# A change to a kernel

A Trainium2 kernel in Tile for eight cores. Each change is traced through the code before it is run; then its result is given, and at the end why.

## The inputs

From the reference program:

~~~python
kernel_name = 'mk_seq_preln_d1_jaxref_r4_e9fa6a'
~~~

The reference program's inputs, by name, type and shape, before any split over the cores:

~~~text
L0_attn_x: bfloat16 [2, 2048, 256]
L0_attn_Wq: bfloat16 [256, 256]
L0_attn_bq: bfloat16 [256]
L0_attn_Wk: bfloat16 [256, 256]
L0_attn_bk: bfloat16 [256]
L0_attn_Wv: bfloat16 [256, 256]
L0_attn_bv: bfloat16 [256]
L0_attn_Wo: bfloat16 [256, 256]
L0_attn_bo: bfloat16 [256]
L0_ffn_rW1: bfloat16 [256, 512]
L0_ffn_rb1: bfloat16 [512]
L0_ffn_rW2: bfloat16 [512, 4]
L0_ffn_rb2: bfloat16 [4]
L0_ffn_We1: bfloat16 [4, 256, 1024]
L0_ffn_be1: bfloat16 [4, 1024]
L0_ffn_We2: bfloat16 [4, 1024, 256]
L0_ffn_be2: bfloat16 [4, 256]
~~~

## The kernel

This version passes the check below. Lines that stand in the diff are not repeated here, as marked.

~~~python
# ... lines 1 to 3 stand in the diff
from concourse import mybir
from concourse.masks import make_identity
F32 = mybir.dt.float32
BF16 = mybir.dt.bfloat16
# ... lines 8 to 13 stand in the diff
HD = 16
E = 4
HID = 1024
RH = 512
# ... lines 18 to 24 stand in the diff
def _band_table():
    i = np.arange(S)
    d = i[:, None] - i[None, :]
    k = np.where(np.abs(d) <= 3, np.exp(-(d.astype(np.float32) ** 2) / np.float32(2.0 * 0.4**2)), 0.0).astype(np.float32)
    L = 0.4 * (k / (k.sum(axis=-1, keepdims=True) + 1e-10))
    tab = np.zeros((4, 128, 7, 128), np.float32)
    def blk(q0, k0):
        return L[q0:q0 + 128, k0:k0 + 128].T
    for r in range(4):
        q = 512 * r
        tab[r, :, 0] = blk(q, q)
        tab[r, :, 1] = blk(q + 128, q + 128)
        tab[r, :, 2] = blk(q + 384, q + 384)
        tab[r, :, 3] = blk(q + 128, q)
        tab[r, :, 4] = blk(q, q + 128)
        if r > 0:
            tab[r, :, 5] = blk(q, q - 128)
        if r < 3:
            tab[r, :, 6] = blk(q + 384, q + 512)
    return tab.astype(ml_dtypes.bfloat16)
# ... lines 45 to 346 stand in the diff
~~~

## The check

Each version is built for the chip and then run in the instruction-level simulator with its race detector on. The run must end, and the outputs must be finite and agree with the reference within bounds. A version can fail by a data race, a semaphore race, a deadlock, NaN or inf, wrong values, a read of memory that it has not written, or a refusal by the build. The simulator fills memory that was never written with NaN and refuses most reads of bytes that still belong to an earlier tile. Tile gives a tile its slot at its first write; tiles of one tag take their slots in the order in which the code first writes them, while other ready work may be reordered; a deadlock over slots is found when the kernel is built.

## Change 1, to the kernel above

~~~diff
--- before.py
+++ after.py
@@ -1,3 +1,4 @@
+import contextlib
 import numpy as np
 import ml_dtypes
 import concourse.bass as bass
@@ -8,6 +9,7 @@
 ACT = mybir.ActivationFunctionType
 ALU = mybir.AluOpType
 AX = mybir.AxisListType
+ENG = mybir.EngineType
 S = 2048
 D = 256
 H = 16
@@ -18,7 +20,7 @@
 TQ = 512
 NKT = S // 128
 EPS = 1e-5
-SHIFT_COEF = 3.6
+SHIFT_COEF = 3.5
 CHUNKS = ((0, 256), (256, 256))
 def input_shard_spec():
     return {"L0_attn_x": ("core_a", None, None)}
@@ -45,302 +47,530 @@
 def kernel(tc, ins, outs):
     nc = tc.nc
     out = outs[0]
-    x_in = ins["L0_attn_x"]
-    xf = x_in.rearrange("b s d -> (b s) d")
+    of = out.rearrange("b s d -> (b s) d")
+    xf = ins["L0_attn_x"].rearrange("b s d -> (b s) d")
     band_dram = nc.inline_tensor(_band_table(), name="band_table")
-    ssel = np.zeros((128, 2, 16), np.float32)
+    hs = np.zeros((128, 33), np.float32)
     for c in range(2):
         for p in range(128):
-            ssel[p, c, c * 8 + p // 16] = SHIFT_COEF**2 / 16.0
-    hsel_dram = nc.inline_tensor(ssel, name="head_sel")
-    onesrow = np.zeros((128, 1), np.float32)
-    onesrow[16::32] = 1.0
-    ones_dram = nc.inline_tensor(onesrow, name="ones_rows")
-    r = nc.sync.snap(nc.sync.partition_id() % 4)
-    offs = [nc.sync.snap(((r + j) % 4) * 512, min_val=0, max_val=1536) for j in range(4)]
-    nc.scalar.preload_act_table_set("natural_log_exp_and_others")
-    import contextlib
+            hs[p, c * 16 + c * 8 + p // 16] = SHIFT_COEF**2 / 16.0
+    hs[16::32, 32] = 1.0
+    cst_dram = nc.inline_tensor(hs, name="consts")
     with contextlib.ExitStack() as ctx:
         const = ctx.enter_context(tc.tile_pool(name="const", bufs=1))
         big = ctx.enter_context(tc.tile_pool(name="big", bufs=1))
         work = ctx.enter_context(tc.tile_pool(name="work", bufs=2))
-        epool = ctx.enter_context(tc.tile_pool(name="epool", bufs=4))
-        hpool = ctx.enter_context(tc.tile_pool(name="hpool", bufs=2))
+        epool = ctx.enter_context(tc.tile_pool(name="epool", bufs=6))
         small = ctx.enter_context(tc.tile_pool(name="small", bufs=4))
         ps_s = ctx.enter_context(tc.tile_pool(name="ps_s", bufs=2, space=bass.MemoryType.PSUM))
         ps_a = ctx.enter_context(tc.tile_pool(name="ps_a", bufs=2, space=bass.MemoryType.PSUM))
         ps_m = ctx.enter_context(tc.tile_pool(name="ps_m", bufs=2, space=bass.MemoryType.PSUM))
+        ctx.enter_context(tc.manual_schedule(engines={ENG.PE, ENG.Activation, ENG.DVE}))
+        def mtile(shape, dt, name):
+            return ps_m.tile(shape, dt, name=name, tag="m")
+        nc.scalar.preload_act_table_set("natural_log_exp_and_others")
+        r = nc.sync.snap(nc.sync.partition_id() % 4)
+        offs = [nc.sync.snap(((r + j) % 4) * 512, min_val=0, max_val=1536) for j in range(4)]
         xt = []
         for j in range(4):
             t = big.tile([128, 4, D], BF16, name=f"x{j}")
             nc.sync.dma_start(out=t[:], in_=xf[bass.ds(offs[j], 512), :].rearrange("(t p) d -> p t d", p=128))
             xt.append(t)
         wnat = {}
-        for nm in ("Wk", "Wq", "Wv", "Wo"):
+        def wload(nm):
             t = const.tile([128, 2, D], BF16, name=nm)
             nc.scalar.dma_start(out=t[:], in_=ins["L0_attn_" + nm].rearrange("(c p) i -> p c i", p=128))
             wnat[nm] = t
-        hsel = const.tile([128, 2, 16], F32, name="hsel")
-        nc.gpsimd.dma_start(out=hsel[:], in_=hsel_dram[:])
-        onecol = const.tile([128, 1], F32, name="onecol")
-        nc.gpsimd.dma_start(out=onecol[:], in_=ones_dram[:])
+        cst = const.tile([128, 33], F32, name="cst")
         def bcast(name, src, n):
             t = const.tile([128, n], BF16, name=name)
-            nc.gpsimd.dma_start(out=t[:], in_=src.partition_broadcast(128))
+            nc.scalar.dma_start(out=t[:], in_=src.partition_broadcast(128))
             return t
+        wload("Wk")
+        wload("Wq")
+        nc.scalar.dma_start(out=cst[:], in_=cst_dram[:])
         bq_bc = bcast("bq_bc", ins["L0_attn_bq"][:], D)
+        wload("Wv")
         bv_bc = bcast("bv_bc", ins["L0_attn_bv"][:], D)
-        bo_bc = bcast("bo_bc", ins["L0_attn_bo"][:], D)
-        rb2_bc = bcast("rb2_bc", ins["L0_ffn_rb2"][:], E)
+        wload("Wo")
         band = const.tile([128, 7, 128], BF16, name="band")
         nc.sync.dma_start(out=band[:], in_=band_dram[bass.ds(r, 1)].rearrange("r p m k -> p (r m) k"))
+        bo_bc = const.tile([128, D], BF16, name="bo_bc")
+        nc.sync.dma_start(out=bo_bc[:], in_=ins["L0_attn_bo"][:].partition_broadcast(128))
+        rb2_bc = const.tile([128, E], BF16, name="rb2_bc")
+        nc.sync.dma_start(out=rb2_bc[:], in_=ins["L0_ffn_rb2"][:].partition_broadcast(128))
         brow = const.tile([36, 128], BF16, name="brow")
-        nc.gpsimd.dma_start(out=brow[0:32, :], in_=ins["L0_ffn_be1"].rearrange("e (c p) -> (e c) p", p=128))
-        nc.gpsimd.dma_start(out=brow[32:36, :], in_=ins["L0_ffn_rb1"].rearrange("(c p) -> c p", p=128))
+        nc.sync.dma_start(out=brow[0:32, :], in_=ins["L0_ffn_be1"].rearrange("e (c p) -> (e c) p", p=128))
+        nc.sync.dma_start(out=brow[32:36, :], in_=ins["L0_ffn_rb1"].rearrange("(c p) -> c p", p=128))
         be2 = const.tile([E, D], BF16, name="be2")
-        nc.gpsimd.dma_start(out=be2[:], in_=ins["L0_ffn_be2"][:])
+        nc.sync.dma_start(out=be2[:], in_=ins["L0_ffn_be2"][:])
         rw1 = const.tile([128, 2, RH], BF16, name="rw1")
         nc.sync.dma_start(out=rw1[:], in_=ins["L0_ffn_rW1"].rearrange("(c p) h -> p c h", p=128))
         rw2 = const.tile([128, 4, E], BF16, name="rw2")
-        nc.gpsimd.dma_start(out=rw2[:], in_=ins["L0_ffn_rW2"].rearrange("(c p) e -> p c e", p=128))
+        nc.sync.dma_start(out=rw2[:], in_=ins["L0_ffn_rW2"].rearrange("(c p) e -> p c e", p=128))
         we1 = const.tile([128, E, 2, HID], BF16, name="we1")
         we2 = const.tile([128, E, 8, D], BF16, name="we2")
         for e in range(E):
             nc.sync.dma_start(out=we1[:, e], in_=ins["L0_ffn_We1"][e].rearrange("(c p) h -> p c h", p=128))
+        for e in range(E):
             nc.sync.dma_start(out=we2[:, e], in_=ins["L0_ffn_We2"][e].rearrange("(c p) d -> p c d", p=128))
         ident = const.tile([128, 128], BF16, name="ident")
         make_identity(nc, ident[:])
+        identf = const.tile([128, 128], F32, name="identf")
         epsc = const.tile([128, 1], F32, name="epsc")
         nc.vector.memset(epsc[:], EPS)
         tinyc = const.tile([128, 1], F32, name="tinyc")
         nc.vector.memset(tinyc[:], 1e-12)
-        kT = big.tile([128, 4, S], BF16, name="kT")
-        qT = big.tile([128, 4, TQ], BF16, name="qT")
-        vx = big.tile([128, NKT, H, HD + 1], BF16, name="vx")
-        nc.gpsimd.memset(vx[:, :, :, HD:HD + 1], 1.0)
+        wkT = const.tile([128, 2, H, 32], BF16, name="wkT")
+        nc.vector.memset(wkT[:].rearrange("p c h d -> p (c h d)").bitcast(F32), 0.0)
         qx = big.tile([128, 4, H, 32], BF16, name="qx")
-        nc.gpsimd.memset(qx[:], 0.0)
+        nc.vector.memset(qx[:].rearrange("p c h d -> p (c h d)").bitcast(F32), 0.0)
+        vx = big.tile([128, NKT, H, 32], BF16, name="vx")
+        for j in range(4):
+            nc.gpsimd.memset(vx[:, 4 * j:4 * j + 4, :, HD:32], 1.0)
+        kT = [[big.tile([128, 512], BF16, name=f"kT{g}_{j}") for j in range(4)] for g in range(4)]
+        qT = [big.tile([128, TQ], BF16, name=f"qT{g}") for g in range(4)]
+        xT = [big.tile([128, 2, 512], BF16, name=f"xT{j}") for j in range(4)]
+        lvT = [big.tile([128, TQ], BF16, name=f"lvT{g}") for g in range(4)]
+        xb = big.tile([128, 4, D], F32, name="xb")
+        wkT_ones = cst[:, 32:33]
+        wk2 = work.tile([128, 2, D], BF16, name="wk2")
+        wk2s = const.tile([128, 2], F32, name="wk2s")
+        for c in range(2):
+            nc.scalar.activation(wk2[:, c, :], wnat["Wk"][:, c, :], ACT.Square, accum_out=wk2s[:, c:c + 1])
         def wt(nm):
-            ps = ps_m.tile([128, 2, D], BF16, name="pwt", tag="m")
+            ps = mtile([128, 2, D], BF16, "pwt")
             for co in range(2):
                 for ci in range(2):
                     nc.tensor.transpose(ps[:, ci, 128 * co:128 * co + 128], wnat[nm][:, co, 128 * ci:128 * ci + 128], ident[:])
             return ps
-        wkT = const.tile([128, 2, H, 32], BF16, name="wkT")
-        nc.gpsimd.memset(wkT[:], 0.0)
-        ps = wt("Wk")
-        nc.vector.tensor_copy(wkT[:, :, :, 0:HD], ps[:].rearrange("p c (h d) -> p c h d", h=H))
-        def wplain(nm):
-            ps = wt(nm)
+        def wplain(nm, ps):
             t = const.tile([128, 2, D], BF16, name=nm + "T")
             nc.vector.tensor_copy(t[:], ps[:])
             return t
-        wqT = wplain("Wq")
-        wk2 = work.tile([128, 2, D], F32, name="wk2")
-        nc.gpsimd.tensor_mul(wk2[:], wnat["Wk"][:], wnat["Wk"][:])
-        wk2s = const.tile([128, 2], F32, name="wk2s")
-        nc.vector.reduce_sum(wk2s[:], wk2[:], axis=AX.X)
-        k2ps = ps_m.tile([128, H], F32, name="k2ps", tag="m")
+        ps = wt("Wk")
+        nc.vector.tensor_copy(wkT[:, :, :, 0:HD], ps[:].rearrange("p c (h d) -> p c h d", h=H))
+        wqT = wplain("Wq", wt("Wq"))
+        k2ps = mtile([128, H], F32, "k2ps")
         for c in range(2):
-            nc.tensor.matmul(k2ps[:], wk2s[:, c:c + 1].to_broadcast([128, 128]), hsel[:, c, :], start=(c == 0), stop=(c == 1))
-        k2 = const.tile([128, H], F32, name="k2")
-        nc.vector.tensor_copy(k2[:], k2ps[:])
+            nc.tensor.matmul(k2ps[:], wk2s[:, c:c + 1].to_broadcast([128, 128]), cst[:, 16 * c:16 * c + 16], start=(c == 0), stop=(c == 1))
+        ncoef = const.tile([128, H], F32, name="ncoef")
+        nc.scalar.activation(ncoef[:], k2ps[:], ACT.Ln, bias=tinyc[:])
+        nc.scalar.activation(ncoef[:], ncoef[:], ACT.Exp, scale=0.5)
         def ln_stats(src, n, nm):
             st = small.tile([128, n, 6], F32, name=nm + "st")
             mv = small.tile([128, n, 2], F32, name=nm + "mv")
             for t in range(n):
                 nc.vector.bn_stats(st[:, t, :], src[:, t, :])
+                if t % 2 == 1:
+                    yield
+            for t in range(n):
                 nc.vector.bn_aggr(mv[:, t, :], st[:, t, :])
             rs = small.tile([128, n], F32, name=nm + "rs")
             nc.scalar.activation(rs[:], mv[:, :, 1], ACT.Ln, bias=epsc[:])
             nc.scalar.activation(rs[:], rs[:], ACT.Exp, scale=-0.5)
             return mv, rs
-        def ln_apply(dst, src, mv, rs, n):
-            for t in range(n):
-                nc.vector.tensor_scalar(dst[:, t, :], src[:, t, :], mv[:, t, 0:1], rs[:, t:t + 1], op0=ALU.subtract, op1=ALU.mult)
-        wvT = None
-        for j in range(4):
-            mv, rs = ln_stats(xt[j], 4, "ln1")
+        def run(gen):
+            while True:
+                try:
+                    next(gen)
+                except StopIteration as s:
+                    return s.value
+        done = set()
+        def prep_x(j):
+            mv, rs = yield from ln_stats(xt[j], 4, "ln1")
+            yield
             xn = work.tile([128, 4, D], BF16, name="xn")
-            ln_apply(xn, xt[j], mv, rs, 4)
-            pt = ps_m.tile([128, 2, 512], BF16, name="pxt", tag="m")
+            if j == 0:
+                for t in range(4):
+                    nc.vector.tensor_scalar(xn[:, t, :], xt[j][:, t, :], mv[:, t, 0:1], rs[:, t:t + 1], op0=ALU.subtract, op1=ALU.mult)
+            else:
+                nmr = small.tile([128, 4], F32, name="nmr")
+                nc.vector.scalar_tensor_tensor(nmr[:], mv[:, :, 0], -1.0, rs[:], op0=ALU.mult, op1=ALU.mult)
+                for t in range(4):
+                    nc.gpsimd.tensor_scalar(xn[:, t, :], xt[j][:, t, :], rs[:, t:t + 1], nmr[:, t:t + 1], op0=ALU.mult, op1=ALU.add)
+                yield
+                yield
+            pt = mtile([128, 2, 512], BF16, "pxt")
+            for t in range(4):
+                for c in range(2):
+                    nc.tensor.transpose(pt[:, c, 128 * t:128 * t + 128], xn[:, t, 128 * c:128 * c + 128], ident[:])
+                if j > 0 and t % 2 == 1:
+                    yield
+            if j == 0:
+                nc.scalar.copy(xT[j][:, 0, :], pt[:, 0, :])
+                nc.vector.tensor_copy(xT[j][:, 1, :], pt[:, 1, :])
+            else:
+                nc.vector.tensor_copy(xT[j][:], pt[:])
+            yield
+        def prep_k(j, g):
+            ps = mtile([128, 512], F32, "pk")
             for c in range(2):
-                for t in range(4):
-                    nc.tensor.transpose(pt[:, c, 128 * t:128 * t + 128], xn[:, t, 128 * c:128 * c + 128], ident[:])
-            xT = work.tile([128, 2, 512], BF16, name="xT")
-            nc.scalar.copy(xT[:], pt[:])
-            if j == 0:
-                for tp in range(2):
-                    ps = ps_m.tile([128, 2, D], F32, name="pq", tag="m")
-                    for tt in range(2):
-                        for c in range(2):
-                            nc.tensor.matmul(ps[:, tt, :], xT[:, c, 128 * (2 * tp + tt):128 * (2 * tp + tt) + 128], wqT[:, c, :], start=(c == 0), stop=(c == 1))
-                    nc.vector.tensor_add(
-                        qx[:, 2 * tp:2 * tp + 2, :, 0:HD],
-                        ps[:].rearrange("p t (h d) -> p t h d", h=H),
-                        bq_bc[:].rearrange("p (o h d) -> p o h d", o=1, h=H).to_broadcast([128, 2, H, HD]))
-                q2 = work.tile([128, 4, H, HD], F32, name="q2")
-                nc.vector.tensor_mul(q2[:], qx[:, :, :, 0:HD], qx[:, :, :, 0:HD])
-                qs = small.tile([128, 4, H], F32, name="qs")
-                nc.vector.reduce_sum(qs[:], q2[:], axis=AX.X)
-                nc.vector.tensor_mul(qs[:], qs[:], k2[:].rearrange("p (o h) -> p o h", o=1).to_broadcast([128, 4, H]))
-                nc.scalar.activation(qs[:], qs[:], ACT.Ln, bias=tinyc[:])
-                nc.scalar.activation(qs[:], qs[:], ACT.Exp, scale=0.5)
-                nc.vector.tensor_scalar_mul(qx[:, :, :, HD], qs[:], -1.0)
-                for g in range(4):
-                    ps = ps_m.tile([128, 512], BF16, name="pqT", tag="m")
-                    for t in range(4):
-                        nc.tensor.transpose(ps[:, 128 * t:128 * t + 128], qx[:, t, 4 * g:4 * g + 4, :].rearrange("p h d -> p (h d)"), ident[:])
-                    nc.vector.tensor_copy(qT[:, g, :], ps[:])
-            for g in range(4):
-                ps = ps_m.tile([128, 512], F32, name="pk", tag="m")
-                for c in range(2):
-                    nc.tensor.matmul(ps[:], wkT[:, c, 4 * g:4 * g + 4, :].rearrange("p h d -> p (h d)"), xT[:, c, :], start=(c == 0), stop=(c == 1))
-                nc.vector.tensor_scalar_add(kT[:, g, 512 * j:512 * j + 512], ps[:], onecol[:])
-            if wvT is None:
-                wvT = wplain("Wv")
+                nc.tensor.matmul(ps[:], wkT[:, c, 4 * g:4 * g + 4, :].rearrange("p h d -> p (h d)"), xT[j][:, c, :], start=(c == 0), stop=(c == 1))
+            if j == 0 and g == 0:
+                nc.scalar.activation(kT[g][j][:], ps[:], ACT.Identity, bias=wkT_ones)
+            else:
+                nc.vector.tensor_scalar_add(kT[g][j][:], ps[:], wkT_ones)
+            done.add(("k", j, g))
+            yield
+        wvT_box = []
+        def prep_wv():
+            wvT_box.append(wplain("Wv", wt("Wv")))
+            yield
+        def prep_v(j):
+            wvT = wvT_box[0]
             for tp in range(2):
-                ps = ps_m.tile([128, 2, D], F32, name="pv", tag="m")
+                ps = mtile([128, 2, D], F32, "pv")
                 for tt in range(2):
                     for c in range(2):
-                        nc.tensor.matmul(ps[:, tt, :], xT[:, c, 128 * (2 * tp + tt):128 * (2 * tp + tt) + 128], wvT[:, c, :], start=(c == 0), stop=(c == 1))
+                        t = 2 * tp + tt
+                        nc.tensor.matmul(ps[:, tt, :], xT[j][:, c, 128 * t:128 * t + 128], wvT[:, c, :], start=(c == 0), stop=(c == 1))
                 nc.vector.tensor_add(
                     vx[:, 4 * j + 2 * tp:4 * j + 2 * tp + 2, :, 0:HD],
                     ps[:].rearrange("p t (h d) -> p t h d", h=H),
                     bv_bc[:].rearrange("p (o h d) -> p o h d", o=1, h=H).to_broadcast([128, 2, H, HD]))
-        woT = wplain("Wo")
-        pb = ps_m.tile([128, 36], BF16, name="pb", tag="m")
-        nc.tensor.transpose(pb[:], brow[:], ident[0:36, 0:36])
+                yield
+            done.add(("v", j))
+        def prep_q():
+            for tp in range(2):
+                ps = mtile([128, 2, D], F32, "pq")
+                for tt in range(2):
+                    for c in range(2):
+                        t = 2 * tp + tt
+                        nc.tensor.matmul(ps[:, tt, :], xT[0][:, c, 128 * t:128 * t + 128], wqT[:, c, :], start=(c == 0), stop=(c == 1))
+                nc.vector.tensor_add(
+                    qx[:, 2 * tp:2 * tp + 2, :, 0:HD],
+                    ps[:].rearrange("p t (h d) -> p t h d", h=H),
+                    bq_bc[:].rearrange("p (o h d) -> p o h d", o=1, h=H).to_broadcast([128, 2, H, HD]))
+        def prep_shift(h0, h1):
+            n = h1 - h0
+            q2 = work.tile([128, 4, n, HD], BF16, name="q2")
+            nc.vector.tensor_mul(q2[:], qx[:, :, h0:h1, 0:HD], qx[:, :, h0:h1, 0:HD])
+            yield
+            qs = small.tile([128, 4, n], F32, name="qs")
+            nc.vector.reduce_sum(qs[:], q2[:], axis=AX.X)
+            nc.scalar.activation(qs[:], qs[:], ACT.Ln, bias=tinyc[:])
+            nc.scalar.activation(qs[:], qs[:], ACT.Exp, scale=0.5)
+            yield
+            nc.vector.scalar_tensor_tensor(
+                qx[:, :, h0:h1, HD], qs[:], -1.0,
+                ncoef[:, h0:h1].rearrange("p (o h) -> p o h", o=1).to_broadcast([128, 4, n]),
+                op0=ALU.mult, op1=ALU.mult)
+            yield
+        def prep_qT(g):
+            ps = mtile([128, 512], BF16, "pqT")
+            for t in range(4):
+                nc.tensor.transpose(ps[:, 128 * t:128 * t + 128], qx[:, t, 4 * g:4 * g + 4, :].rearrange("p h d -> p (h d)"), ident[:])
+            nc.vector.tensor_copy(qT[g][:], ps[:])
+            done.add(("q", g))
+            yield
+        woT = const.tile([128, 4, D], BF16, name="woT")
+        def prep_wo():
+            wop = work.tile([128, 2, H, 32], BF16, name="wop", bufs=1)
+            nc.gpsimd.memset(wop[:], 0.0)
+            nc.gpsimd.tensor_copy(wop[:, :, :, 0:HD], wnat["Wo"][:].rearrange("p c (h d) -> p c h d", h=H))
+            yield
+            ps = mtile([128, 4, D], BF16, "pwo")
+            for g in range(4):
+                for co in range(2):
+                    nc.tensor.transpose(ps[:, g, 128 * co:128 * co + 128], wop[:, co, 4 * g:4 * g + 4, :].rearrange("p h d -> p (h d)"), ident[:])
+            nc.vector.tensor_copy(woT[:], ps[:])
+            done.add("wo")
+            yield
         bcol = const.tile([128, 36], F32, name="bcol")
-        nc.vector.tensor_copy(bcol[:], pb[:])
-        lv = big.tile([128, 4, D], F32, name="lv")
-        for t in range(4):
-            ps = ps_m.tile([128, H, HD], F32, name="plv", tag="m")
-            own = (0, 1, 1, 2)[t]
-            prev = ((NKT - 1, 5) if t == 0 else (t - 1, 3))
-            nxt = ((4, 6) if t == 3 else (t + 1, 4))
-            for n, (kt, m) in enumerate((prev, (t, own), nxt)):
-                nc.tensor.matmul(ps[:], band[:, m, :], vx[:, kt, :, 0:HD], start=(n == 0), stop=(n == 2))
-            nc.vector.tensor_copy(lv[:, t, :].rearrange("p (h d) -> p h d", h=H), ps[:])
-        xb = big.tile([128, 4, D], F32, name="xb")
-        for t in range(4):
-            nc.gpsimd.tensor_add(xb[:, t, :], xt[0][:, t, :], bo_bc[:])
-        every = big.tile([128, 8, 4, D], BF16, name="every")
-        mine = big.tile([128, 4, D], BF16, name="mine")
-        x1 = big.tile([128, 4, D], F32, name="x1")
-        for q0, W in CHUNKS:
+        def prep_misc():
+            pb = mtile([128, 36], BF16, "pb")
+            nc.tensor.transpose(pb[:], brow[:], ident[0:36, 0:36])
+            nc.vector.tensor_copy(bcol[:], pb[:])
+            nc.gpsimd.tensor_copy(identf[:], ident[:])
+            yield
+            for t in range(4):
+                nc.gpsimd.tensor_add(xb[:, t, :], xt[0][:, t, :], bo_bc[:])
+            done.add("misc")
+            yield
+        def prep_lv(g):
+            ps = mtile([128, 512], F32, "plv")
+            for t in range(4):
+                own = (0, 1, 1, 2)[t]
+                prev = ((NKT - 1, 5) if t == 0 else (t - 1, 3))
+                nxt = ((4, 6) if t == 3 else (t + 1, 4))
+                for n, (kt, m) in enumerate((prev, (t, own), nxt)):
+                    nc.tensor.matmul(ps[:, 128 * t:128 * t + 128], vx[:, kt, 4 * g:4 * g + 4, :].rearrange("p h d -> p (h d)"), band[:, m, :], start=(n == 0), stop=(n == 2))
+                if t % 2 == 1:
+                    yield
+            nc.vector.tensor_copy(lvT[g][:], ps[:])
+            done.add(("lv", g))
+            yield
+        side = []
+        def pump(n):
+            while n > 0 and side:
+                gen = side.pop(0)
+                try:
+                    next(gen)
+                    side.insert(0, gen)
+                    n -= 1
+                except StopIteration:
+                    pass
+        def require(tag):
+            while tag not in done:
+                assert side, tag
+                pump(1)
+        every = [big.tile([128, 8, w // 128, D], BF16, name=f"every{ci}") for ci, (_, w) in enumerate(CHUNKS)]
+        mine = [big.tile([128, w // 128, D], BF16, name=f"mine{ci}") for ci, (_, w) in enumerate(CHUNKS)]
+        run(prep_x(0))
+        prep_q()
+        run(prep_shift(0, 4))
+        run(prep_k(0, 0))
+        run(prep_qT(0))
+        side.append(prep_wv())
+        side.append(prep_v(0))
+        for j in range(1, 4):
+            side.append(prep_x(j))
+            side.append(prep_k(j, 0))
+            side.append(prep_v(j))
+        side.append(prep_shift(4, 16))
+        for g in range(1, 4):
+            side.append(prep_qT(g))
+            for j in range(4):
+                side.append(prep_k(j, g))
+        for g in range(4):
+            side.append(prep_lv(g))
+        side.append(prep_misc())
+        side.append(prep_wo())
+        attnT = {}
+        def post_group(ci, g, acc, W, q0):
+            zb = small.tile([128, W], F32, name="zb")
+            nc.vector.stream_shuffle(zb[:], acc[:], [HD] * 32)
+            rz = small.tile([128, W], F32, name="rz")
+            nc.vector.reciprocal(rz[:], zb[:])
+            yield
+            require(("lv", g))
+            t1 = small.tile([128, W], BF16, name="at1")
+            nc.vector.scalar_tensor_tensor(t1[:], acc[:], 0.6, rz[:], op0=ALU.mult, op1=ALU.mult)
+            nc.vector.tensor_add(attnT[ci][:, g, :], t1[:], lvT[g][:, q0:q0 + W])
+            done.add(("attn", ci, g))
+            yield
+        def attention(ci, rate, burst=None, burst_at=None):
+            q0, W = CHUNKS[ci]
+            KU = 512 // W
+            NB = NKT // KU
+            attnT[ci] = big.tile([128, 4, W], BF16, name=f"attnT{ci}")
+            units = [(g, kb) for g in range(4) for kb in range(NB)]
+            stiles = {}
+            etiles = {}
+            accs = {}
+            def qk(g, kb, hp):
+                s = ps_s.tile([128, 2, KU, W], F32, name="s", tag="s")
+                for ku in range(KU):
+                    kt = kb * KU + ku
+                    j, o = kt // 4, 128 * (kt % 4)
+                    for hh in range(2):
+                        row = 32 * (2 * hp + hh)
+                        nc.tensor.matmul(s[:, hh, ku, :], kT[g][j][row:row + HD + 1, o:o + 128], qT[g][row:row + HD + 1, q0:q0 + W], start=True, stop=True)
+                stiles[g, kb, hp] = s
+            def ex(g, kb, hp):
+                ee = epool.tile([128, 2, KU, W], BF16, name="ee")
+                nc.scalar.activation(ee[:], stiles.pop((g, kb, hp))[:], ACT.Exp, scale=0.25)
+                etiles[g, kb, hp] = ee
+            def pv(g, kb):
+                if kb == 0:
+                    accs[g] = ps_a.tile([128, W], F32, name="acc", tag="a")
+                acc = accs[g]
+                ee = [etiles.pop((g, kb, hp)) for hp in range(2)]
+                for ku in range(KU):
+                    kt = kb * KU + ku
+                    for i in range(4):
+                        nc.tensor.matmul(acc[32 * i:32 * i + 32, :], vx[:, kt, 4 * g + i, :], ee[i // 2][:, i % 2, ku, :], start=(kt == 0), stop=(kt == NKT - 1))
+                if kb == NB - 1:
+                    side.insert(0, post_group(ci, g, acc, W, q0))
+            def need(u):
+                g, kb = u
+                require(("q", g))
+                for ku in range(KU):
+                    require(("k", (kb * KU + ku) // 4, g))
+            need(units[0])
+            for hp in range(2):
+                qk(*units[0], hp)
+            for n, u in enumerate(units):
+                if burst is not None and n == burst_at:
+                    burst()
+                nu = units[n + 1] if n + 1 < len(units) else None
+                if nu:
+                    need(nu)
+                for hp in range(2):
+                    ex(*u, hp)
+                    if nu:
+                        qk(*nu, hp)
+                    pump(rate[hp])
+                for ku in range(KU):
+                    require(("v", (u[1] * KU + ku) // 4))
+                pv(*u)
+        x1 = [big.tile([128, w // 128, D], F32, name=f"x1_{ci}") for ci, (_, w) in enumerate(CHUNKS)]
+        ffn = {}
+        def mid(ci):
+            q0, W = CHUNKS[ci]
             nq = W // 128
             t0 = q0 // 128
-            KU = 512 // W
-            attn = work.tile([128, nq, D], BF16, name="attn")
-            for g in range(4):
-                acc = ps_a.tile([128, nq, 4, HD + 1], F32, name="acc", tag="a")
-                first = True
-                for kb in range(NKT // KU):
-                    for hp in range(2):
-                        s = ps_s.tile([128, 2, KU, W], F32, name="s", tag="s")
-                        for ku in range(KU):
-                            for hh in range(2):
-                                row = 32 * (2 * hp + hh)
-                                kt = kb * KU + ku
-                                nc.tensor.matmul(s[:, hh, ku, :], kT[row:row + HD + 1, g, 128 * kt:128 * kt + 128], qT[row:row + HD + 1, g, q0:q0 + W], start=True, stop=True)
-                        ee = epool.tile([128, 2, KU, W], BF16, name="ee")
-                        nc.scalar.activation(ee[:], s[:], ACT.Exp, scale=0.25)
-                        for hh in range(2):
-                            for ku in range(KU):
-                                for t in range(nq):
-                                    kt = kb * KU + ku
-                                    h = 2 * hp + hh
-                                    nc.tensor.matmul(acc[:, t, h, :], ee[:, hh, ku, 128 * t:128 * t + 128], vx[:, kt, 4 * g + h, :], start=first, stop=(kt == NKT - 1), skip_group_check=True)
-                                    first = False
-                rz = small.tile([128, nq, 4], F32, name="rz")
-                nc.vector.reciprocal(rz[:], acc[:, :, :, HD])
-                nc.vector.tensor_scalar_mul(rz[:], rz[:], 0.6)
-                tmp = small.tile([128, nq, 4, HD], F32, name="atmp")
-                nc.vector.tensor_mul(tmp[:], acc[:, :, :, 0:HD], rz[:].rearrange("p t (h o) -> p t h o", o=1).to_broadcast([128, nq, 4, HD]))
-                nc.vector.tensor_add(attn[:, :, 64 * g:64 * g + 64], tmp[:].rearrange("p t h d -> p t (h d)"), lv[:, t0:t0 + nq, 64 * g:64 * g + 64])
-            pt = ps_m.tile([128, 2, W], BF16, name="paT", tag="m")
-            for c in range(2):
-                for t in range(nq):
-                    nc.tensor.transpose(pt[:, c, 128 * t:128 * t + 128], attn[:, t, 128 * c:128 * c + 128], ident[:])
-            aT = work.tile([128, 2, W], BF16, name="aT")
-            nc.vector.tensor_copy(aT[:], pt[:])
-            for t in range(nq):
-                ps = ps_m.tile([128, D], F32, name="po", tag="m")
+            for t in range(nq):
+                ps = mtile([128, D], F32, "po")
+                for g in range(4):
+                    nc.tensor.matmul(ps[:], attnT[ci][:, g, 128 * t:128 * t + 128], woT[:, g, :], start=(g == 0), stop=(g == 3))
+                nc.vector.tensor_add(x1[ci][:, t, :], ps[:], xb[:, t0 + t, :])
+                yield
+            mv, rs = yield from ln_stats(x1[ci], nq, "ln2")
+            yield
+            xn2 = work.tile([128, nq, D], F32, name="xn2")
+            pt = mtile([128, 2, W], F32, "pxT2")
+            for t in range(nq):
+                nc.vector.tensor_scalar(xn2[:, t, :], x1[ci][:, t, :], mv[:, t, 0:1], rs[:, t:t + 1], op0=ALU.subtract, op1=ALU.mult)
+            yield
+            for t in range(nq):
                 for c in range(2):
-                    nc.tensor.matmul(ps[:], aT[:, c, 128 * t:128 * t + 128], woT[:, c, :], start=(c == 0), stop=(c == 1))
-                nc.vector.tensor_add(x1[:, t0 + t, :], ps[:], xb[:, t0 + t, :])
-            x1c = x1[:, t0:t0 + nq, :]
-            mv, rs = ln_stats(x1c, nq, "ln2")
-            xn2 = work.tile([128, nq, D], BF16, name="xn2")
-            ln_apply(xn2, x1c, mv, rs, nq)
-            pt = ps_m.tile([128, 2, W], BF16, name="pxT2", tag="m")
-            for c in range(2):
-                for t in range(nq):
-                    nc.tensor.transpose(pt[:, c, 128 * t:128 * t + 128], xn2[:, t, 128 * c:128 * c + 128], ident[:])
-            xT2 = work.tile([128, 2, W], BF16, name="xT2")
-            nc.vector.tensor_copy(xT2[:], pt[:])
-            rh = work.tile([128, 4, W], BF16, name="rh")
-            for c4 in range(4):
-                ps = ps_m.tile([128, W], F32, name="prh", tag="m")
-                for c in range(2):
-                    nc.tensor.matmul(ps[:], rw1[:, c, 128 * c4:128 * c4 + 128], xT2[:, c, :], start=(c == 0), stop=(c == 1))
-                nc.scalar.activation(rh[:, c4, :], ps[:], ACT.Gelu, bias=bcol[:, 32 + c4:33 + c4])
+                    nc.tensor.transpose(pt[:, c, 128 * t:128 * t + 128], xn2[:, t, 128 * c:128 * c + 128], identf[:])
+            xh = work.tile([128, 2, W], BF16, name="xh")
+            nc.vector.tensor_copy(xh[:], pt[:])
+            xl = work.tile([128, 2, W], BF16, name="xl")
+            nc.vector.tensor_sub(xl[:], pt[:], xh[:])
+            ffn[ci] = (xh, xl)
+            done.add(("mid", ci))
+            yield
+        def router_gelu(ci):
+            q0, W = CHUNKS[ci]
+            xh, xl = ffn[ci]
+            rhf = work.tile([128, 4, W], F32, name="rhf", bufs=1)
+            for cp in range(2):
+                s = ps_s.tile([128, 2, W], F32, name="srh", tag="s")
+                for cc in range(2):
+                    c4 = 2 * cp + cc
+                    n = 0
+                    for xx in (xh, xl):
+                        for c in range(2):
+                            nc.tensor.matmul(s[:, cc, :], rw1[:, c, 128 * c4:128 * c4 + 128], xx[:, c, :], start=(n == 0), stop=(n == 3))
+                            n += 1
+                for cc in range(2):
+                    c4 = 2 * cp + cc
+                    nc.scalar.activation(rhf[:, c4, :], s[:, cc, :], ACT.Gelu, bias=bcol[:, 32 + c4:33 + c4])
+            rh = work.tile([128, 4, W], BF16, name="rh", bufs=1)
+            nc.vector.tensor_copy(rh[:], rhf[:])
+            rl = work.tile([128, 4, W], BF16, name="rl", bufs=1)
+            nc.vector.tensor_sub(rl[:], rhf[:], rh[:])
+            return rh, rl
+        def router_logits(ci, rh, rl):
+            q0, W = CHUNKS[ci]
+            nq = W // 128
+            lg = small.tile([128, nq, 8], F32, name="lg")
+            nc.vector.memset(lg[:, :, E:8], -3.0e38)
+            m8 = small.tile([128, nq, 8], F32, name="m8")
+            mask = small.tile([128, nq, E], F32, name="mask")
+            nd = small.tile([128, nq, E], F32, name="nd")
+            ps = mtile([128, nq, E], F32, "plg")
+            for t in range(nq):
+                n = 0
+                for rr in (rh, rl):
+                    for c4 in range(4):
+                        nc.tensor.matmul(ps[:, t, :], rr[:, c4, 128 * t:128 * t + 128], rw2[:, c4, :], start=(n == 0), stop=(n == 7))
+                        n += 1
+            nc.vector.tensor_add(lg[:, :, 0:E], ps[:], rb2_bc[:].rearrange("p (o e) -> p o e", o=1).to_broadcast([128, nq, E]))
+            for t in range(nq):
+                nc.vector.max(m8[:, t, :], lg[:, t, :])
+                nc.vector.tensor_scalar(nd[:, t, :], lg[:, t, 0:E], m8[:, t, 0:1], -0.5, op0=ALU.subtract, op1=ALU.mult)
+            th = small.tile([128, nq, E], F32, name="th")
+            nc.scalar.activation(th[:], nd[:], ACT.Tanh)
+            for t in range(nq):
+                nc.vector.tensor_copy(m8[:, t, 2:8], lg[:, t, E:E + 1].to_broadcast([128, 6]))
+                lr = small.tile([128, 8], F32, name="lr")
+                nc.vector.match_replace(lr[:], m8[:, t, :], lg[:, t, :], -3.2e38)
+                nc.vector.tensor_scalar(mask[:, t, :], lr[:, 0:E], -3.1e38, None, op0=ALU.is_le)
+            return th, mask
+        cws = {}
+        def router_weights(ci, th, mask):
+            q0, W = CHUNKS[ci]
+            nq = W // 128
             cw = small.tile([128, nq, E], F32, name="cw")
+            den = small.tile([128, nq, E], F32, name="den")
+            nc.vector.tensor_scalar_add(den[:], th[:], 1.0)
+            nc.vector.reciprocal(den[:], den[:])
+            nc.vector.tensor_scalar(th[:], th[:], -1.0, 1.0, op0=ALU.mult, op1=ALU.add)
+            nc.vector.tensor_mul(th[:], th[:], den[:])
+            sm = small.tile([128, nq], F32, name="sm")
+            nc.vector.reduce_sum(sm[:], th[:], axis=AX.X)
+            nc.vector.reciprocal(sm[:], sm[:])
+            for t in range(nq):
+                nc.vector.scalar_tensor_tensor(cw[:, t, :], th[:, t, :], sm[:, t:t + 1], mask[:, t, :], op0=ALU.mult, op1=ALU.mult)
             cwb = small.tile([128, nq, E], BF16, name="cwb")
-            for t in range(nq):
-                ps = ps_m.tile([128, E], F32, name="plg", tag="m")
-                for c4 in range(4):
-                    nc.tensor.matmul(ps[:], rh[:, c4, 128 * t:128 * t + 128], rw2[:, c4, :], start=(c4 == 0), stop=(c4 == 3))
-                lg = small.tile([128, 8], F32, name="lg")
-                nc.vector.memset(lg[:, E:8], -3.0e38)
-                nc.vector.tensor_add(lg[:, 0:E], ps[:], rb2_bc[:])
-                m8 = small.tile([128, 8], F32, name="m8")
-                nc.vector.max(m8[:], lg[:])
-                nc.vector.tensor_copy(m8[:, 2:8], lg[:, E:E + 1].to_broadcast([128, 6]))
-                lr = small.tile([128, 8], F32, name="lr")
-                nc.vector.match_replace(lr[:], m8[:], lg[:], -3.2e38)
-                mask = small.tile([128, E], F32, name="mask")
-                nc.vector.tensor_scalar(mask[:], lr[:, 0:E], -3.1e38, None, op0=ALU.is_le)
-                nm = small.tile([128, 1], F32, name="nm")
-                nc.vector.tensor_scalar_mul(nm[:], m8[:, 0:1], -1.0)
-                pe = small.tile([128, E], F32, name="pe")
-                nc.scalar.activation(pe[:], lg[:, 0:E], ACT.Exp, bias=nm[:])
-                sm = small.tile([128, 1], F32, name="sm")
-                nc.vector.reduce_sum(sm[:], pe[:], axis=AX.X)
-                nc.vector.reciprocal(sm[:], sm[:])
-                nc.vector.scalar_tensor_tensor(cw[:, t, :], pe[:], sm[:], mask[:], op0=ALU.mult, op1=ALU.mult)
             nc.vector.tensor_copy(cwb[:], cw[:])
-            pc = ps_m.tile([E, W], BF16, name="pcw", tag="m")
+            cws[ci] = cw
+            yield
+            pc = mtile([E, W], BF16, "pcw")
             for t in range(nq):
                 nc.tensor.transpose(pc[:, 128 * t:128 * t + 128], cwb[:, t, :], ident[:])
             cwT = small.tile([E, W], BF16, name="cwT")
             nc.vector.tensor_copy(cwT[:], pc[:])
-            facc = work.tile([128, nq, D], F32, name="facc")
-            for t in range(nq):
-                ps = ps_m.tile([128, D], F32, name="pb2", tag="m")
+            yield
+            for t in range(nq):
+                ps = mtile([128, D], F32, "pb2")
                 nc.tensor.matmul(ps[:], cwT[:, 128 * t:128 * t + 128], be2[:], start=True, stop=True)
-                nc.vector.tensor_add(facc[:, t, :], ps[:], x1[:, t0 + t, :])
+                nc.vector.tensor_add(x1[ci][:, t, :], ps[:], x1[ci][:, t, :])
+            yield
+        hTs = {}
+        def w1_gelu(ci, e):
+            q0, W = CHUNKS[ci]
+            xh, _ = ffn[ci]
+            NP = 1024 // W
+            hT = work.tile([128, 8, W], BF16, name=f"hT{e}", bufs=1)
+            hTs[ci, e] = hT
+            for cp in range(8 // NP):
+                s = ps_s.tile([128, NP, W], F32, name="sh", tag="s")
+                for cc in range(NP):
+                    c8 = NP * cp + cc
+                    for c in range(2):
+                        nc.tensor.matmul(s[:, cc, :], we1[:, e, c, 128 * c8:128 * c8 + 128], xh[:, c, :], start=(c == 0), stop=(c == 1))
+                for cc in range(NP):
+                    c8 = NP * cp + cc
+                    nc.scalar.activation(hT[:, c8, :], s[:, cc, :], ACT.Gelu, bias=bcol[:, 8 * e + c8:8 * e + c8 + 1])
+        def w2(ci, e):
+            q0, W = CHUNKS[ci]
+            for t in range(W // 128):
+                ps = mtile([128, D], F32, "py")
+                for c8 in range(8):
+                    nc.tensor.matmul(ps[:], hTs[ci, e][:, c8, 128 * t:128 * t + 128], we2[:, e, c8, :], start=(c8 == 0), stop=(c8 == 7))
+                    if c8 % 2 == 1 and c8 < 7:
+                        yield
+                dst = x1[ci][:, t, :] if e < E - 1 else mine[ci][:, t, :]
+                nc.vector.scalar_tensor_tensor(dst, ps[:], cws[ci][:, t, e:e + 1], x1[ci][:, t, :], op0=ALU.mult, op1=ALU.add)
+                yield
+        def gather(ci):
+            q0, W = CHUNKS[ci]
+            nq = W // 128
+            with tc.collective(replica_groups=[list(range(8))], shared_outs=[every[ci][:]], sems=1) as cc:
+                (recv,) = cc.sems
+                inc = cc.remote_dma_broadcast_einops(
+                    every[ci][:].rearrange("p r t d -> p r (t d)"), mine[ci][:].rearrange("p t d -> p (t d)"),
+                    remote_sem=recv, repeat="R p f -> S p R f")
+                cc.wait_inc(recv, inc, acquire=[every[ci][:]])
+            for t in range(nq):
+                nc.sync.dma_start(
+                    out=of.rearrange("(r s) d -> s r d", r=8)[q0 + 128 * t:q0 + 128 * t + 128, :, :],
+                    in_=every[ci][:, :, t, :])
+        box = {}
+        def burst(ci):
+            require(("mid", ci))
+            rh, rl = router_gelu(ci)
             for e in range(E):
-                hT = hpool.tile([128, 8, W], BF16, name="hT")
-                for c8 in range(8):
-                    ps = ps_m.tile([128, W], F32, name="ph", tag="m")
-                    for c in range(2):
-                        nc.tensor.matmul(ps[:], we1[:, e, c, 128 * c8:128 * c8 + 128], xT2[:, c, :], start=(c == 0), stop=(c == 1))
-                    nc.scalar.activation(hT[:, c8, :], ps[:], ACT.Gelu, bias=bcol[:, 8 * e + c8:8 * e + c8 + 1])
-                for t in range(nq):
-                    ps = ps_m.tile([128, D], F32, name="py", tag="m")
-                    for c8 in range(8):
-                        nc.tensor.matmul(ps[:], hT[:, c8, 128 * t:128 * t + 128], we2[:, e, c8, :], start=(c8 == 0), stop=(c8 == 7))
-                    dst = facc[:, t, :] if e < E - 1 else mine[:, t0 + t, :]
-                    nc.vector.scalar_tensor_tensor(dst, ps[:], cw[:, t, e:e + 1], facc[:, t, :], op0=ALU.mult, op1=ALU.add)
-        with tc.collective(replica_groups=[list(range(8))], shared_outs=[every[:]], sems=1) as cc:
-            (recv,) = cc.sems
-            inc = cc.remote_dma_broadcast_einops(
-                every[:].rearrange("p r t d -> p r (t d)"), mine[:].rearrange("p t d -> p (t d)"),
-                remote_sem=recv, repeat="R p f -> S p R f")
-            cc.wait_inc(recv, inc, acquire=[every[:]])
-        of = out.rearrange("b s d -> (b s) d")
-        for b in range(8):
-            eng = nc.sync if b % 2 == 0 else nc.scalar
-            eng.dma_start(out=of[512 * b:512 * b + 512, :].rearrange("(t p) d -> p t d", p=128), in_=every[:, b])
+                w1_gelu(ci, e)
+                if e == 0:
+                    th, mask = router_logits(ci, rh, rl)
+            side.append(router_weights(ci, th, mask))
+            for e in range(E):
+                side.append(w2(ci, e))
+            side.append(gather_gen(ci))
+        def gather_gen(ci):
+            gather(ci)
+            yield
+        attention(0, (2, 3))
+        side.append(mid(0))
+        attention(1, (1, 2), burst=lambda: burst(0), burst_at=12)
+        pump(10**6)
+        run(mid(1))
+        burst(1)
+        pump(10**6)
~~~

### Trace

1. The diff, hunk by hunk.
- Imports: `contextlib` moves up and `ENG` is new. `SHIFT_COEF` goes from 3.6 to 3.5.
- Constants: one `cst` [128,33] replaces `hsel` and `onecol`. DMAs move off gpsimd.
- Pools: `epool` goes to 6 bufs and `hpool` is gone. `manual_schedule` covers PE, Activation and DVE.
- Prep becomes generators. `kT`, `qT`, `xT` and `lvT` are split into tiles, and `vx` heads are padded to 32 columns.
- Attention: `acc` is transposed, heads sit in quadrants, and QK of the next unit is issued ahead.
- `mid`, the router, `w1_gelu`, `w2` and `gather` become functions of the chunk `ci`. `burst(0)` is called inside `attention(1)` and uses tag "s".

2. Constants. `hs[p, c * 16 + c * 8 + p // 16]` lands at columns 0..7 for c=0 and 24..31 for c=1. The reads `cst[:, 16 * c:16 * c + 16]` therefore give heads 0..7 and 8..15. `hs[16::32, 32] = 1.0` gives rows 16, 48, 80 and 112, which are the rows `row + HD` that QK contracts with K=17. `ncoef` is exp(0.5 ln(k2 + tiny)), and `qs` likewise holds |q|, so the shift row is -|q|·coef·|k|, as before. This closes.

3. Padding. `vx[..., HD:32]` is memset to 1.0 and `[0:HD]` is written by `prep_v`. Row 16 of each `acc` quadrant is then the softmax sum. `stream_shuffle(zb, acc, [HD] * 32)` copies partition 16 of each quadrant to its 32 partitions, so pad rows hold 0.6·Z/Z, which is finite. `wop` is zeroed before its heads are copied, so the pad rows of `woT` are zero and the pads drop out. `wkT` and `qx` are zeroed whole. No unwritten byte is read here.

4. PSUM size. Tag "s" is [128,2,KU,W] fp32 with KU=2 and W=256: 4096 B, two banks. Two bufs take four banks. "a" takes two one-bank slots. The largest "m" tile is 2 KiB (`pxT2`, `pxt`, `pwo`), so two banks. The total is eight, which fits exactly. `sh` has NP=4: 4·256·4 = 4096 B, which fits an "s" slot.

5. PSUM accumulation. Do the four `acc` groups clear each other? `start=(kt == 0)` is issued for each i on `acc[32*i:32*i+32, :]`, which is a different quadrant. The Trainium skill's PSUM page says the bits are cleared over the bank and only the quadrants written, so the groups are independent. Do two QK row tiles write one bank? `hh` selects the bank (KU·W·4 = 2 KiB) and the row is `32 * (2 * hp + hh)`, so within one tile each bank sees one row tile. In `plv` each t closes its three-matmul group before the next starts, so a cleared bit does no harm.

6. Generator re-entry. `post_group` calls `require(("lv", g))` while it is itself popped from `side`. The nested pump takes later generators, then the outer pump reinserts `post_group`. No generator is resumed while running. `prep_misc` and `prep_wo` stand ahead of `mid(0)` in `side`, so `identf`, `xb` and `woT` are traced before `mid(0)` reads them.

7. SBUF in bytes per partition, counting every slot, before padding.
- const: about 50316. big: 92160.
- work: 2048 (`wk2`) + 4096 (`xn`) + 3072 (`q2`) + 2048 (`wop`) + 4096 (`xn2`) + 4096 (`xh`, `xl`) + 8192 (`rhf`, `rh`, `rl`) + 16384 (hT) = 44032.
- epool: 6·2048 = 12288. small: about 15360.

The sum is about 214156, against about 208 KiB. Several tags have fewer tiles than bufs: `wk2` has one tile for two slots, and `cwT` has two tiles for four slots. If only used slots count, at least 2048 B drop out and the sum fits. The skill gives the limit only as about 208 KiB, and how unused slots are counted is not shown. This stays an open refusal risk.

8. The "s" slots in `attention`. Before the loop, `qk(*units[0], 0)` and `qk(*units[0], 1)` fill both slots. In trip n=0, `ex(u0,0)` frees slot 0, `qk(u1,0)` takes it, `ex(u0,1)` frees slot 1, and `qk(u1,1)` takes it. Trip n=11 ends the same way: `stiles` holds units[12] = (g=1, kb=4) with hp 0 and 1, both written and neither read. In the last trip (n=31) `nu` is None and both slots drain.

9. The call inside the loop. `attention(1, (1, 2), burst=lambda: burst(0), burst_at=12)` reaches `if burst is not None and n == burst_at: burst()` at the top of trip 12, before `ex(*u, hp)`. Does anything free a slot first? `burst(0)` does `require(("mid", 0))`, whose work uses `mtile` and DVE, not tag "s". Then `router_gelu(0)` does `s = ps_s.tile([128, 2, W], F32, name="srh", tag="s")` and writes it by matmul. That is a third live tile of a tag with `bufs=2`.

10. Can the slot still come free? The release of a units[12] tile needs its reader, `nc.scalar.activation(ee[:], stiles.pop(...)[:], ACT.Exp, ...)`, which is traced after `burst()` returns. `tc.manual_schedule(engines={ENG.PE, ENG.Activation, ENG.DVE})` names Activation, so its queue is taken to follow the order written. There `nc.scalar.activation(rhf[:, c4, :], s[:, cc, :], ACT.Gelu, ...)` stands before that Exp, and the Trainium skill calls the ScalarE queue strict FIFO. The cycle:
- the `srh` matmul waits for a slot;
- the slot waits for Exp of unit 12;
- Exp stands behind Gelu on Activation;
- Gelu waits for the `srh` matmul.

Lifting Exp above Gelu would break it, but holding written order on Activation forbids that.

11. The remaining places. The second `burst(1)` runs after the attention loop with both "s" slots drained, and would be fine. `hT{e}` with `bufs=1` is reused only after `pump(10**6)` has traced `w2(0, e)`. `rhf`, `rh` and `rl` of chunk 0 are read inside `burst(0)`. `every[ci]` and `mine[ci]` are separate per chunk, so the two gathers share no buffer.

12. Weighing. The cycle of steps 9 and 10 does not depend on timing: two slots, two unread tiles, and a third first write whose consumer precedes the freeing reads. It should be found as a slot deadlock at build. Next is the narrow space total of step 7, which would be a refusal if every slot is reserved in full. The arithmetic, padding and accumulation showed no fault. The forecast is a deadlock at `burst(0)` in trip 12.

Verdict before the run: it deadlocks (chance of passing: 12 in 100).

### Result

The version was refused by the build.

~~~text
ValueError: Not enough space for pool "small" with 15.5 kb per partition, max_allocated=0 in MemoryType.SB. There was 13.5625 kb per partition left
Pool allocated at kernel.py:77
~~~

## Trying a fix

Step 7 found the space risk: "small" asks for 15.5 kb and 13.5625 kb remain, so 1984 bytes are missing. One slot fewer for `xn2` frees 2048, and `wk2`, written once, frees 1024. Steps 9 and 10 found the deadlock behind it; `burst` needs at least one "s" slot drained.

~~~diff
--- before.py
+++ after.py
@@ -135,5 +135,5 @@
         xb = big.tile([128, 4, D], F32, name="xb")
         wkT_ones = cst[:, 32:33]
-        wk2 = work.tile([128, 2, D], BF16, name="wk2")
+        wk2 = work.tile([128, 2, D], BF16, name="wk2", bufs=1)
         wk2s = const.tile([128, 2], F32, name="wk2s")
         for c in range(2):
@@ -395,5 +395,8 @@
                 if burst is not None and n == burst_at:
                     burst()
-                nu = units[n + 1] if n + 1 < len(units) else None
+                    need(u)
+                    for hp in range(2):
+                        qk(*u, hp)
+                nu = units[n + 1] if n + 1 < len(units) and (burst is None or n + 1 != burst_at) else None
                 if nu:
                     need(nu)
@@ -420,5 +423,5 @@
             mv, rs = yield from ln_stats(x1[ci], nq, "ln2")
             yield
-            xn2 = work.tile([128, nq, D], F32, name="xn2")
+            xn2 = work.tile([128, nq, D], F32, name="xn2", bufs=1)
             pt = mtile([128, 2, W], F32, "pxT2")
             for t in range(nq):
~~~

The two slots free 3072 bytes, so 16.5625 kb stand against 15.5 kb. `mid(1)` writes `xn2` after the transposes of `mid(0)` are traced, so one slot suffices. Trip 11 now issues no QK ahead, both its "s" tiles have their Exp before `burst(0)`, and unit 12 gets its QK afterwards. The remaining risk is a fault that the refusal hid, in the collectives, the shuffle or the numbers; it weighs moderately. Chance of passing: 73 in 100.

The patched version passed the check.

The run confirms that 3072 bytes freed in `work` let `small` fit; the patched version was not run on a chip. The patch cures the fault, giving up the second `xn2` slot and unit 12's early QK. No run tested the freed slots without the reordering, so the deadlock stays unproven. `zb` and `rz` with fewer slots would also save space.

## Why change 1 failed

By the tile pool's rule, a tag is charged all its `bufs` slots, each as large as its largest tile padded to 32 B, even where fewer tiles exist. The Trainium skill's SBUF page gives the limit of about 208 KiB. Before the change `small` held no [128,W] fp32 tiles; `zb` and `rz` now take 1024 B in each of four slots, 8192 B together. The old `rz` took 128 B in its four slots and `atmp`, which is gone, took 2048 B, so these tags add 6016 B net.

On a chip. The build refuses this version, so no program exists and nothing reaches a chip.

The trace in hindsight. Step 7 held the answer and set it aside. Its sum of 214156 was already more than 1,100 B over about 208 KiB. It then assumed relief: "If only used slots count, at least 2048 B drop out and the sum fits." Nothing supported that; `cwT` with two tiles is charged four slots.

The step also summed "before padding". Padding `small` tag by tag turns 15360 into 15872 and `const` from 50316 into 50464, giving 214816 in all, about 2,000 B over. Both corrections point the same way. The message puts the shortfall at 1984 B.

Step 12 therefore ranked the two faults wrongly, calling the space total merely narrow. The message shows that the pool refusal came first.

The slot deadlock of steps 9 and 10 was never shown by a run. The patched version issues no QK ahead when `n + 1 == burst_at` and calls `burst()` after both "s" tiles have been read. Its pass is consistent with that reasoning and does not prove it.

To carry over. When a change adds tags to a Tile pool near the SBUF limit, charge each tag its full `bufs` times its largest tile padded to 32 B, even if fewer tiles are ever written. A total over the limit on that count is a refusal, not an open risk.
